# Fill-slot placement reworked to a per-pair work budget, with the next row's x transposes and layernorm moved earlier in the steady iteration

A Trainium2 kernel in raw Bass, reviewed for correctness before it was run.

## The reference

~~~python
import numpy as np
import jax
import jax.numpy as jnp
def _softmax(x, axis=-1):
    return jax.nn.softmax(x, axis=axis)
def _gelu(x):
    return jax.nn.gelu(x, approximate=True)
def _silu(x):
    return jax.nn.silu(x)
def _sigmoid(x):
    return jax.nn.sigmoid(x)
def _layernorm(x, axis=-1, eps=1e-05):
    m = jnp.mean(x, axis=axis, keepdims=True)
    v = jnp.var(x, axis=axis, keepdims=True)
    return (x - m) / jnp.sqrt(v + eps)
def _scatter_add(tgt, idx, src, axis=0):
    return tgt.at[idx].add(src)
def _segment_sum(src, seg, n):
    return jax.ops.segment_sum(src, seg, n)
kernel_name = 'mk_sandwich_d1_jaxref_r4_19d24e'
def setup_inputs(seed: int=0):
    np.random.seed(seed)
    _w = jnp.asarray
    def _L0_attn_setup():
        import jax, jax.numpy as jnp
        import numpy as np
        D_MODEL = 256
        D_STATE = 16
        EXPAND = 2
        D_CONV = 4
        D_INNER = D_MODEL * EXPAND
        DT_RANK = 64
        BATCH = 2
        SEQLEN = 512
        def _causal_conv_silu(x, w, b):
            K = w.shape[-1]
            xc = jnp.transpose(x, (0, 2, 1))
            xc = jnp.pad(xc, ((0, 0), (0, 0), (K - 1, 0)))
            y = jax.lax.conv_general_dilated(xc, w, (1,), 'VALID', dimension_numbers=('NCH', 'OIH', 'NCH'), feature_group_count=w.shape[0])
            y = y + b[None, :, None]
            return jax.nn.silu(jnp.transpose(y, (0, 2, 1)))
        def _ssm_scan(x, dt, A, Bm, Cm, D, z):
            def step(h, inp):
                x_t, dt_t, B_t, C_t = inp
                dA = jnp.exp(dt_t[:, :, None] * A[None])
                h = dA * h + (dt_t * x_t)[:, :, None] * B_t[:, None, :]
                y = jnp.einsum('bdn,bn->bd', h, C_t) + D * x_t
                return (h, y)
            Bz, L, Di = x.shape
            h0 = jnp.zeros((Bz, Di, A.shape[1]), x.dtype)
            xs = (x.swapaxes(0, 1), dt.swapaxes(0, 1), Bm.swapaxes(0, 1), Cm.swapaxes(0, 1))
            _, ys = jax.lax.scan(step, h0, xs)
            return ys.swapaxes(0, 1) * jax.nn.silu(z)
        def _branch(x_in, z, conv_w, conv_b, xp_w, dt_w, dt_b, A_log, Dp):
            xc = _causal_conv_silu(x_in, conv_w, conv_b)
            proj = xc @ xp_w.T
            dt, Bm, Cm = jnp.split(proj, [DT_RANK, DT_RANK + D_STATE], axis=-1)
            dt = jax.nn.softplus(dt @ dt_w.T + dt_b)
            return _ssm_scan(xc, dt, -jnp.exp(A_log), Bm, Cm, Dp, z)
        key = jax.random.key(seed)
        ks = jax.random.split(key, 16)
        s = 0.02
        inp = {'u': jax.random.normal(ks[0], (BATCH, SEQLEN, D_MODEL), jnp.float32), 'in_proj_w': jax.random.normal(ks[1], (2 * D_INNER, D_MODEL), jnp.float32) * s, 'out_proj_w': jax.random.normal(ks[2], (D_MODEL, D_INNER), jnp.float32) * s, 'fwd_conv_w': jax.random.normal(ks[3], (D_INNER, 1, D_CONV), jnp.float32) * 0.1, 'fwd_conv_b': jax.random.normal(ks[4], (D_INNER,), jnp.float32) * 0.01, 'fwd_x_proj_w': jax.random.normal(ks[5], (DT_RANK + 2 * D_STATE, D_INNER), jnp.float32) * s, 'fwd_dt_w': jax.random.normal(ks[6], (D_INNER, DT_RANK), jnp.float32) * s, 'fwd_dt_b': jax.random.normal(ks[7], (D_INNER,), jnp.float32) * 0.01, 'fwd_A_log': jnp.tile(jnp.log(jnp.arange(1, D_STATE + 1, dtype=jnp.float32)), (D_INNER, 1)), 'fwd_D': jnp.ones((D_INNER,), jnp.float32), 'bwd_conv_w': jax.random.normal(ks[8], (D_INNER, 1, D_CONV), jnp.float32) * 0.1, 'bwd_conv_b': jax.random.normal(ks[9], (D_INNER,), jnp.float32) * 0.01, 'bwd_x_proj_w': jax.random.normal(ks[10], (DT_RANK + 2 * D_STATE, D_INNER), jnp.float32) * s, 'bwd_dt_w': jax.random.normal(ks[11], (D_INNER, DT_RANK), jnp.float32) * s, 'bwd_dt_b': jax.random.normal(ks[12], (D_INNER,), jnp.float32) * 0.01, 'bwd_A_log': jnp.tile(jnp.log(jnp.arange(1, D_STATE + 1, dtype=jnp.float32)), (D_INNER, 1)), 'bwd_D': jnp.ones((D_INNER,), jnp.float32)}
        return inp
    _L0_attn_in = _L0_attn_setup()
    def _L0_ffn_setup():
        import jax, jax.numpy as jnp
        import numpy as np
        DIM = 256
        HIDDEN = 768
        SCALE = 1.0 / 127.0
        def _dequant(w_int, dtype):
            return w_int.astype(dtype) * jnp.asarray(SCALE, dtype)
        key = jax.random.key(seed)
        k_x, k_g, k_u, k_d = jax.random.split(key, 4)
        x = jax.random.normal(k_x, (4, 512, DIM), dtype=jnp.float32)
        w_gate = jax.random.randint(k_g, (HIDDEN, DIM), -127, 128, dtype=jnp.int32)
        w_up = jax.random.randint(k_u, (HIDDEN, DIM), -127, 128, dtype=jnp.int32)
        w_down = jax.random.randint(k_d, (DIM, HIDDEN), -127, 128, dtype=jnp.int32)
        return {'x': x, 'w_gate': w_gate, 'w_up': w_up, 'w_down': w_down}
    _L0_ffn_in = _L0_ffn_setup()
    _d = {'L0_attn_u': _L0_attn_in['u'], 'L0_attn_in_proj_w': _L0_attn_in['in_proj_w'], 'L0_attn_out_proj_w': _L0_attn_in['out_proj_w'], 'L0_attn_fwd_conv_w': _L0_attn_in['fwd_conv_w'], 'L0_attn_fwd_conv_b': _L0_attn_in['fwd_conv_b'], 'L0_attn_fwd_x_proj_w': _L0_attn_in['fwd_x_proj_w'], 'L0_attn_fwd_dt_w': _L0_attn_in['fwd_dt_w'], 'L0_attn_fwd_dt_b': _L0_attn_in['fwd_dt_b'], 'L0_attn_fwd_A_log': _L0_attn_in['fwd_A_log'], 'L0_attn_fwd_D': _L0_attn_in['fwd_D'], 'L0_attn_bwd_conv_w': _L0_attn_in['bwd_conv_w'], 'L0_attn_bwd_conv_b': _L0_attn_in['bwd_conv_b'], 'L0_attn_bwd_x_proj_w': _L0_attn_in['bwd_x_proj_w'], 'L0_attn_bwd_dt_w': _L0_attn_in['bwd_dt_w'], 'L0_attn_bwd_dt_b': _L0_attn_in['bwd_dt_b'], 'L0_attn_bwd_A_log': _L0_attn_in['bwd_A_log'], 'L0_attn_bwd_D': _L0_attn_in['bwd_D'], 'L0_ffn_w_gate': _L0_ffn_in['w_gate'], 'L0_ffn_w_up': _L0_ffn_in['w_up'], 'L0_ffn_w_down': _L0_ffn_in['w_down']}
    _x0 = _d['L0_attn_u']
    _d['L0_attn_u'] = jax.random.normal(jax.random.fold_in(jax.random.key(seed), 1), (8, 512, 256), dtype=_x0.dtype)
    del _x0
    return _d
def reference(L0_attn_u, L0_attn_in_proj_w, L0_attn_out_proj_w, L0_attn_fwd_conv_w, L0_attn_fwd_conv_b, L0_attn_fwd_x_proj_w, L0_attn_fwd_dt_w, L0_attn_fwd_dt_b, L0_attn_fwd_A_log, L0_attn_fwd_D, L0_attn_bwd_conv_w, L0_attn_bwd_conv_b, L0_attn_bwd_x_proj_w, L0_attn_bwd_dt_w, L0_attn_bwd_dt_b, L0_attn_bwd_A_log, L0_attn_bwd_D, L0_ffn_w_gate, L0_ffn_w_up, L0_ffn_w_down):
    def _L0_attn_ref(u, in_proj_w, out_proj_w, fwd_conv_w, fwd_conv_b, fwd_x_proj_w, fwd_dt_w, fwd_dt_b, fwd_A_log, fwd_D, bwd_conv_w, bwd_conv_b, bwd_x_proj_w, bwd_dt_w, bwd_dt_b, bwd_A_log, bwd_D):
        import jax, jax.numpy as jnp
        import numpy as np
        D_MODEL = 256
        D_STATE = 16
        EXPAND = 2
        D_CONV = 4
        D_INNER = D_MODEL * EXPAND
        DT_RANK = 64
        BATCH = 2
        SEQLEN = 512
        def _causal_conv_silu(x, w, b):
            K = w.shape[-1]
            xc = jnp.transpose(x, (0, 2, 1))
            xc = jnp.pad(xc, ((0, 0), (0, 0), (K - 1, 0)))
            y = jax.lax.conv_general_dilated(xc, w, (1,), 'VALID', dimension_numbers=('NCH', 'OIH', 'NCH'), feature_group_count=w.shape[0])
            y = y + b[None, :, None]
            return jax.nn.silu(jnp.transpose(y, (0, 2, 1)))
        def _ssm_scan(x, dt, A, Bm, Cm, D, z):
            def step(h, inp):
                x_t, dt_t, B_t, C_t = inp
                dA = jnp.exp(dt_t[:, :, None] * A[None])
                h = dA * h + (dt_t * x_t)[:, :, None] * B_t[:, None, :]
                y = jnp.einsum('bdn,bn->bd', h, C_t) + D * x_t
                return (h, y)
            Bz, L, Di = x.shape
            h0 = jnp.zeros((Bz, Di, A.shape[1]), x.dtype)
            xs = (x.swapaxes(0, 1), dt.swapaxes(0, 1), Bm.swapaxes(0, 1), Cm.swapaxes(0, 1))
            _, ys = jax.lax.scan(step, h0, xs)
            return ys.swapaxes(0, 1) * jax.nn.silu(z)
        def _branch(x_in, z, conv_w, conv_b, xp_w, dt_w, dt_b, A_log, Dp):
            xc = _causal_conv_silu(x_in, conv_w, conv_b)
            proj = xc @ xp_w.T
            dt, Bm, Cm = jnp.split(proj, [DT_RANK, DT_RANK + D_STATE], axis=-1)
            dt = jax.nn.softplus(dt @ dt_w.T + dt_b)
            return _ssm_scan(xc, dt, -jnp.exp(A_log), Bm, Cm, Dp, z)
        xz = u @ in_proj_w.T
        x_in, z = jnp.split(xz, 2, axis=-1)
        y_fwd = _branch(x_in, z, fwd_conv_w, fwd_conv_b, fwd_x_proj_w, fwd_dt_w, fwd_dt_b, fwd_A_log, fwd_D)
        x_flip, z_flip = (x_in[:, ::-1, :], z[:, ::-1, :])
        y_bwd = _branch(x_flip, z_flip, bwd_conv_w, bwd_conv_b, bwd_x_proj_w, bwd_dt_w, bwd_dt_b, bwd_A_log, bwd_D)[:, ::-1, :]
        return (y_fwd + y_bwd) @ out_proj_w.T
    def _L0_ffn_ref(x, w_gate, w_up, w_down):
        import jax, jax.numpy as jnp
        import numpy as np
        DIM = 256
        HIDDEN = 768
        SCALE = 1.0 / 127.0
        def _dequant(w_int, dtype):
            return w_int.astype(dtype) * jnp.asarray(SCALE, dtype)
        wg = _dequant(w_gate, x.dtype)
        wu = _dequant(w_up, x.dtype)
        wd = _dequant(w_down, x.dtype)
        gate = jnp.einsum('bsd,hd->bsh', x, wg)
        up = jnp.einsum('bsd,hd->bsh', x, wu)
        h = jax.nn.silu(gate) * up
        return jnp.einsum('bsh,dh->bsd', h, wd)
    x = L0_attn_u
    x = x + _layernorm(_L0_attn_ref(_layernorm(x, axis=-1), L0_attn_in_proj_w, L0_attn_out_proj_w, L0_attn_fwd_conv_w, L0_attn_fwd_conv_b, L0_attn_fwd_x_proj_w, L0_attn_fwd_dt_w, L0_attn_fwd_dt_b, L0_attn_fwd_A_log, L0_attn_fwd_D, L0_attn_bwd_conv_w, L0_attn_bwd_conv_b, L0_attn_bwd_x_proj_w, L0_attn_bwd_dt_w, L0_attn_bwd_dt_b, L0_attn_bwd_A_log, L0_attn_bwd_D), axis=-1)
    x = x + _layernorm(_L0_ffn_ref(_layernorm(x, axis=-1), L0_ffn_w_gate, L0_ffn_w_up, L0_ffn_w_down), axis=-1)
    return x
_drawn_inputs = setup_inputs
def setup_inputs(seed=0):
    import zlib
    import numpy as np
    out = dict(_drawn_inputs(seed))
    spreads = {'L0_attn_fwd_D': (1.0, 0.2), 'L0_attn_bwd_D': (1.0, 0.2)}
    factors = {'L0_attn_fwd_x_proj_w': 27.996,
     'L0_attn_fwd_dt_w': 64.0,
     'L0_attn_fwd_dt_b': 64.0,
     'L0_attn_fwd_A_log': 64.0,
     'L0_attn_bwd_x_proj_w': 27.859,
     'L0_attn_bwd_dt_w': 64.0,
     'L0_attn_bwd_dt_b': 64.0,
     'L0_attn_bwd_A_log': 64.0}
    for name, (base, spread) in spreads.items():
        noise = np.random.default_rng([zlib.crc32(name.encode()), seed]).standard_normal(out[name].shape)
        drawn = base * np.exp(spread * noise) if base else spread * noise
        out[name] = jnp.asarray(drawn.astype(out[name].dtype))
    for name, factor in factors.items():
        out[name] = (out[name] * factor).astype(out[name].dtype)
    return out
~~~

## The kernel before

This version passed the check below.

Parts that the change does not touch are left out, as marked.

~~~python
from contextlib import ExitStack
import concourse.bass as bass
from concourse import mybir
F32 = mybir.dt.float32
I32 = mybir.dt.int32
ALU = mybir.AluOpType
ACT = mybir.ActivationFunctionType
P = 128
BATCH, L, D_MODEL = 8, 512, 256
D_INNER, N_STATE, DT_RANK, D_CONV = 512, 16, 64, 4
HIDDEN = 768
J = D_INNER // P
K_MODEL = D_MODEL // P
T = L // P
H = HIDDEN // P
PROJ = DT_RANK + 2 * N_STATE
BIAS_ROW = PROJ
PAD = D_CONV - 1
STEPS = 2 * N_STATE
SLOTS = STEPS * J
RING = 4
BEHIND = 0
GATE_SLOT = J + BEHIND - 1
SLOT_WORK = 1.2
DT_GAP = 6
NORM_GAP = {"norm_x1": (2, 3), "norm_in": (2, 3)}
LN_EPS = 1e-5
SCALE = 1.0 / 127.0
A_LOG_MAX = 84.0
TAIL, HERE, NEXT = -1, 0, 1
WORK = {"dt_bwd": (1, 1), "dt_fwd": (1, 1), "gated_t": (.5, 1), "out_proj": (4, 4), "z": (2, 2), "x1_t": (.5, 1),
        "gate_proj": (2, 2), "up_proj": (2, 2), "down_proj": (6, 6), "x_t": (.5, 1), "in_proj": (2, 2),
        "conv_fwd": (4, 4), "conv_bwd": (4, 4), "x_proj": (4, 4), "c_t": (.5, 1), "d_term": (2, 2)}
def several(name, whose, args, first=0):
    return [(name, k, whose, first) for k in args]
START = (
    [("norm_in", 0, HERE, 0)] + several("x_t", HERE, range(K_MODEL))
    + [(name, j, HERE, 0) for j in range(J) for name in ("in_proj", "conv_fwd")]
    + [("x_proj", 0, HERE, 0)] + several("dt_fwd", HERE, [0]) + [("c_t", 0, HERE, 0)] + several("dt_fwd", HERE, range(1, J)))
FIRST_ONLY = (
    several("conv_bwd", HERE, range(J), 2) + [("x_proj", 1, HERE, 0), ("c_t", 1, HERE, 0)]
    + [x for k in (0, 2) for x in several("dt_bwd", HERE, [k]) + several("d_term", HERE, [k]) + several("z", HERE, [k, k + 1])
       + several("dt_bwd", HERE, [k + 1]) + several("d_term", HERE, [k + 1])] + [("norm_in", 0, NEXT, 0)])
OTHERS_ONLY = (
    several("d_term", HERE, range(2, T)) + [("gate", 0, TAIL, GATE_SLOT)] + several("gated_t", TAIL, range(J), GATE_SLOT + 2)
    + [("out_proj", 0, TAIL, 0), ("x_proj", 1, HERE, 0), ("out_proj", 1, TAIL, 0), ("norm_x1", 0, TAIL, 0)]
    + several("z", HERE, range(T)) + [("c_t", 1, HERE, 0), ("dt_bwd", 0, HERE, 0)] + several("x1_t", TAIL, range(K_MODEL))
    + several("gate_proj", TAIL, range(0, 2)) + several("up_proj", TAIL, range(0, 2)) + [("dt_bwd", 1, HERE, 0)]
    + several("gate_proj", TAIL, range(2, 4)) + several("up_proj", TAIL, range(2, 4)) + [("dt_bwd", 2, HERE, 0)]
    + several("gate_proj", TAIL, range(4, 6)) + several("up_proj", TAIL, range(4, 6)) + [("norm_in", 0, NEXT, 0)]
    + [("dt_bwd", 3, HERE, 0)] + several("down_proj", TAIL, range(2)))
AFTER = (
    several("x_t", NEXT, range(K_MODEL)) + several("in_proj", NEXT, range(J)) + several("conv_fwd", NEXT, range(J))
    + [("x_proj", 0, NEXT, 0)] + [(name, j, NEXT, 0) for j in range(J) for name in ("dt_fwd", "conv_bwd")]
    + [("c_t", 0, NEXT, 0)] + several("d_term", NEXT, range(0, 2)))
LAGS = {
    "sp": {"": (4, {"gate": 0, "z": 0, "down_proj": 6})},
    "act": {"": (4, {})},
    "dve": {"stats": (0, {}), "": (2, {"gate": 0, "up_proj": 0})},
    "pool": {"sum": (6, {}), "dt": (8, {}), "": (10, {})},
}
PAIRED = {("z", k, HERE): ("z", k + 1, HERE) for k in range(0, T, 2)}
PAIRED |= {("conv_fwd", j, NEXT): ("conv_fwd", j + 1, NEXT) for j in range(0, J, 2)}
PAIRED |= {("conv_bwd", j, HERE): ("conv_bwd", j + 1, HERE) for j in range(0, J, 2)}
PAIRED |= {("gate_proj", i, TAIL): ("gate_proj", i + 1, TAIL) for i in range(0, H, 2)}
ON_VECTOR = ("out_proj", "down_proj", "up_proj")
LAYERNORMS = ("in", "attn", "x1", "ffn")
STATS = ("norm_in", "norm_x1", "out_proj", "down_proj")
def needs(name, arg):
    return {
        "in_proj": [("x_t", k) for k in range(K_MODEL)],
        "conv_fwd": [("in_proj", arg)], "conv_bwd": [("in_proj", arg)],
        "x_proj": [("conv_bwd" if arg else "conv_fwd", j) for j in range(J)],
        "c_t": [("x_proj", arg)], "dt_fwd": [("x_proj", 0)], "dt_bwd": [("x_proj", 1)],
        "d_term": [("conv_bwd", j) for j in range(J)],
        "out_proj": [("gated_t", k) for k in range(J)],
        "gate_proj": [("x1_t", k) for k in range(K_MODEL)],
        "down_proj": [("up_proj", i) for i in range(H)],
    }.get(name, [])
def place(order, on_vector):
    out, fills, done, last_dt, ready = [], [], 0.0, -DT_GAP, 0
    last = {}
    for name, arg, whose, first in order:
        if name not in WORK:
            slot = max(first, out[-1][0] + NORM_GAP[name][0] if name in NORM_GAP else 0)
            ready = slot + NORM_GAP.get(name, (0, 0))[1]
            last[name, arg, whose] = slot
            out.append((slot, name, arg, whose, 0))
            continue
        work, chunks = WORK[name]
        if name in ("x1_t", "x_t"):
            first = max(first, ready)
        if name in ("dt_fwd", "dt_bwd"):
            first = max(first, last_dt + DT_GAP)
        for use in fills[-2:-1] + [x for x in last if x[:2] in needs(name, arg) and x[2] == whose]:
            lag, by_name = LAGS["dve"][""] if use[0] in on_vector else (0, {})
            first = max(first, last[PAIRED.get(use, use)] + by_name.get(use[0], lag) + 1)
        for chunk in range(chunks):
            done = max(done, first * SLOT_WORK)
            slot = int(done / SLOT_WORK + 1e-6) // 2 * 2 + 1
            out.append((slot, name, arg, whose, chunk))
            done += work / chunks
        last[name, arg, whose] = slot
        fills.append((name, arg, whose))
        if name in ("dt_fwd", "dt_bwd"):
            last_dt = slot
    assert out[-1][0] < SLOTS, out[-1]
    lists = {"pe": sorted(out, key=lambda x: x[0])}
    for engine, lags in LAGS.items():
        mine = []
        for name, arg, whose in last:
            slot = last[PAIRED.get((name, arg, whose), (name, arg, whose)) if engine == "act" else (name, arg, whose)]
            for part, (lag, by_name) in lags.items():
                if part and name not in (STATS if part == "stats" else ("dt_fwd", "dt_bwd")):
                    continue
                mine.append((min((slot + by_name.get(name, lag)) // 2 * 2 + 1, SLOTS - 1), name, arg, whose, part))
        lists[engine] = sorted(mine, key=lambda x: x[0])
    return lists
def in_order(order):
    lists = {"pe": [(0, name, arg, whose, chunk) for name, arg, whose, _ in order for chunk in range(WORK.get(name, (0, 1))[1])]}
    for engine, lags in LAGS.items():
        lists[engine] = [(0, name, arg, whose, part) for name, arg, whose, _ in order for part in lags if not part or name in (STATS if part == "stats" else ("dt_fwd", "dt_bwd"))]
    return lists
STARTING = in_order(START)
FIRST = place(FIRST_ONLY + AFTER, (*ON_VECTOR, "d_term"))
OTHER = place(OTHERS_ONLY + AFTER, ON_VECTOR)
ENDING = in_order([x for x in OTHERS_ONLY if x[2] == TAIL])
def fill_numbers():
    order = [(0, x) for x in STARTING["pe"]]
    for it in range(BATCH):
        order += [(it + x[3], x) for x in (OTHER if it else FIRST)["pe"] if it + x[3] < BATCH]
    order += [(BATCH - 1, x) for x in ENDING["pe"]]
    fills = [(row, *x[1:3]) for row, x in order if x[1] in WORK and x[4] == 0]
    assert len(set(fills)) == len(fills)
    return {x: n for n, x in enumerate(fills)}
FILL_NUMBERS = fill_numbers()
PER_ITERATION = len([x for x in OTHER["pe"] if x[1] in WORK and x[4] == 0])
assert PER_ITERATION % 2 == 0
class Row:
    def __init__(self, number, i=None, step=0):
        self.number, self.i, self.step = number, i, step
        self.parity = number % 2
    def __add__(self, n):
        return Row(self.number + n, self.i, self.step)
    def count(self, per, more):
        fixed = per * self.number + more
        if self.i is None:
            return fixed if fixed > 0 else None
        return self.i * (per * self.step) + fixed
    def first(self):
        return self.i is None and self.number == 0
    def last(self):
        return self.i is None and self.number == BATCH - 1
    def index(self):
        return self.number if self.i is None else self.i * self.step + self.number
class Fill:
    def __init__(self, row, name, arg):
        self.row = row
        self.number = FILL_NUMBERS[row.number, name, arg]
        self.bank = self.number % 2
    def later(self, per_iteration):
        return 0 if self.row.i is None else self.row.i * (per_iteration * self.row.step)
    def filled(self):
        return self.later(PER_ITERATION) + (self.number + 1)
    def emptied(self, after=1):
        half = self.number // 2 + after
        return self.later(PER_ITERATION // 2) + half if half > 0 else None
def wait(eng, semaphore, value):
    if value is not None:
        eng.wait_ge(semaphore, value)
def walk(eng, engine, unit, piece, drain):
    def iteration(row, lists, following):
        for slot in range(SLOTS):
            unit(row, slot)
            for _, name, arg, whose, part in (x for x in lists[engine] if x[0] == slot):
                if whose != NEXT or following:
                    piece(row + whose, name, arg, part)
    def pieces(row, lists):
        for _, name, arg, _, part in lists[engine]:
            piece(row, name, arg, part)
    pieces(Row(0), STARTING)
    iteration(Row(0), FIRST, True)
    with eng.Fori(0, (BATCH - 2) // 2) as i:
        iteration(Row(1, i, 2), OTHER, True)
        iteration(Row(2, i, 2), OTHER, True)
    iteration(Row(BATCH - 1), OTHER, False)
    drain(Row(BATCH - 1))
    pieces(Row(BATCH - 1), ENDING)
def build(nc, a, out):
    ctx = ExitStack()
    with ctx:
        def sb(name, shape, dt=F32):
            return ctx.enter_context(nc.sbuf_tensor(name, shape, dt))
        def sem(name):
            return ctx.enter_context(nc.semaphore(name))
        decay = ctx.enter_context(nc.psum_tensor("decay", [P, RING, L], F32))
        h_t = ctx.enter_context(nc.psum_tensor("h_t", [P, 2, D_INNER], F32))
        banks = ctx.enter_context(nc.psum_tensor("banks", [P, 2, 512], F32))
        w_in = sb("w_in", [P, K_MODEL, 2 * D_INNER])
        w_conv = sb("w_conv", [P, 2, J, D_CONV])
        b_conv = sb("b_conv", [P, 2, J])
        conv_diag = sb("conv_diag", [P, 2, J, D_CONV, P])
        w_skip = sb("w_skip", [P, 2, J])
        skip_diag = sb("skip_diag", [P, 2, J, P])
        w_xproj = sb("w_xproj", [P, 2, J, PROJ])
        w_dt = sb("w_dt", [PROJ + 1, 2, D_INNER])
        a_neg = sb("a_neg", [P, 2, J, N_STATE])
        w_out = sb("w_out", [P, J, D_MODEL])
        w_gate = sb("w_gate", [P, K_MODEL, HIDDEN])
        w_up = sb("w_up", [P, K_MODEL, HIDDEN])
        w_down = sb("w_down", [P, H, D_MODEL])
        ident = sb("ident", [P, P])
        eps = sb("eps", [P, 1])
        marker = sb("marker", [P, 1])
        x = sb("x", [P, T, D_MODEL])
        x1 = sb("x1", [P, T, D_MODEL])
        normed_t = sb("normed_t", [P, K_MODEL, L])
        stats = sb("stats", [P, T, 6])
        mean_vars = {k: sb(f"mean_var_{k}", [P, T, 2]) for k in LAYERNORMS}
        log_vars = {k: sb(f"log_var_{k}", [P, T]) for k in LAYERNORMS}
        rstds = {k: sb(f"rstd_{k}", [P, T]) for k in LAYERNORMS}
        shifts = sb("shifts", [P, T])
        x_in = sb("x_in", [P, J, L + 2 * PAD])
        xc = sb("xc", [P, 2, J, L])
        proj = sb("proj", [PROJ + 1, 2, L])
        c_nat = sb("c_nat", [P, 2, 2, T, N_STATE])
        sp_e = sb("sp_e", [P, L])
        sp_log = sb("sp_log", [P, L])
        sp_w = sb("sp_w", [P, L])
        sp_relu = sb("sp_relu", [P, L])
        dt = sb("dt", [P, 2, J, L])
        dtx = sb("dtx", [P, 2, J, L])
        b_wide = sb("b_wide", [P, RING, L])
        drive = sb("drive", [P, RING, L])
        h = sb("h", [P, 2, J, L])
        acc = sb("acc", [P, 2, T, D_INNER])
        z = sb("z", [P, T, D_INNER])
        hidden = sb("hidden", [P, H, L])
        gated_t = hidden[:, 0:J, :]
        normed = hidden[:, J:H, :].rearrange("p i (t d) -> p (i t) d", d=D_MODEL)
        gate_i32 = acc[:, :, :, :].rearrange("p a t d -> p (a t d)")[:, 0:K_MODEL * HIDDEN].bitcast(I32)
        up_i32 = acc[:, :, :, :].rearrange("p a t d -> p (a t d)")[:, K_MODEL * HIDDEN:2 * K_MODEL * HIDDEN].bitcast(I32)
        down_i32 = hidden[:, :, :].rearrange("p a b -> p (a b)")[:, 0:H * D_MODEL].bitcast(I32)
        b_rows = nc.dram_tensor("b_rows", (2, 2, N_STATE, L), F32, kind="Internal").ap()
        w_in_loaded, w_conv_loaded, w_rest_loaded, w_int_loaded = map(sem, ("w_in_loaded", "w_conv_loaded", "w_rest_loaded", "w_int_loaded"))
        ident_zeroed, ident_made, consts_made = map(sem, ("ident_zeroed", "ident_made", "consts_made"))
        rows_made, diag_made = map(sem, ("rows_made", "diag_made"))
        a_min, a_exp, a_made, int_cast = map(sem, ("a_min", "a_exp", "a_made", "int_cast"))
        x_loaded, x1_loaded, out_stored = map(sem, ("x_loaded", "x1_loaded", "out_stored"))
        decay_made, drive_made, scan_made = map(sem, ("decay_made", "drive_made", "scan_made"))
        reset_made = sem("reset_made")
        h_t_made, acc_made = map(sem, ("h_t_made", "acc_made"))
        b_wide_loaded = [sem(f"b_wide_loaded{k}") for k in range(RING)]
        b_stored = [sem(f"b_stored{r}") for r in range(2)]
        bank_filled = sem("bank_filled")
        bank_emptied = [sem(f"bank_emptied{k}") for k in range(2)]
        correction_made, exp_made, log_made, one_plus_made = map(sem, ("correction_made", "exp_made", "log_made", "one_plus_made"))
        softplus_summed, dt_made, dtx_made = map(sem, ("softplus_summed", "dt_made", "dtx_made"))
        gated = sem("gated")
        sig_made = sem("sig_made")
        ln = {k: {e: sem(f"ln_{k}_{e}") for e in ("stats", "mean", "log", "rstd", "normed", "shift", "added")} for k in LAYERNORMS}
        BANK = lambda f: banks[:, f.bank, :]
        def emptied(eng, row, *needs, free=None):
            for k in range(2):
                uses = [f for f in (Fill(row, name, arg) for name, arg in needs) if f.bank == k]
                if free is not None and free.bank == k:
                    wait(eng, bank_emptied[k], free.emptied(after=0))
                elif uses:
                    eng.wait_ge(bank_emptied[k], max(uses, key=lambda f: f.number).emptied())
        block = ctx.enter_context(nc.Block())
        @block.sync
        def _(sp):
            def load_x(row):
                number = row.index()
                if not row.first():
                    sp.wait_ge(bank_filled, Fill(row + -1, "x_t", K_MODEL - 1).filled())
                sp.dma_start(x[:, :, :], a["u"][bass.ds(number, 1)].rearrange("b (t p) d -> p (b t) d", p=P)).then_inc(x_loaded, 16)
            def load_x1(row):
                number = row.index()
                wait(sp, out_stored, row.count(32, 0))
                sp.dma_start(x1[:, :, :], a["u"][bass.ds(number, 1)].rearrange("b (t p) d -> p (b t) d", p=P)).then_inc(x1_loaded, 16)
            def load_b(row, step):
                r, n = divmod(step, N_STATE)
                if n == 0 and row.i is None:
                    sp.wait_ge(b_stored[r], row.count(16, 16))
                wait(sp, drive_made, row.count(SLOTS, J * (step - RING + 1)))
                sp.dma_start(b_wide[:, step % RING, :], b_rows[row.parity, r, n:n + 1, :].partition_broadcast(P)
                             ).then_inc(b_wide_loaded[step % RING], 16)
            sp.dma_start(x[:, :, :], a["u"][0:1].rearrange("b (t p) d -> p (b t) d", p=P)).then_inc(x_loaded, 16)
            sp.dma_start(w_in[:, :, :], a["in_proj_w"].rearrange("(k p) n -> p k n", p=P)).then_inc(w_in_loaded, 16)
            for r, d in enumerate(("fwd", "bwd")):
                sp.dma_start(w_xproj[:, r, :, :], a[f"{d}_x_proj_w"].rearrange("(j p) n -> p j n", p=P)).then_inc(w_rest_loaded, 16)
                sp.dma_start(w_dt[0:DT_RANK, r, :], a[f"{d}_dt_w"]).then_inc(w_rest_loaded, 16)
                sp.dma_start(w_dt[BIAS_ROW:BIAS_ROW + 1, r, :], a[f"{d}_dt_b"].rearrange("(o n) -> o n", o=1)).then_inc(w_rest_loaded, 16)
            sp.dma_start(w_out[:, :, :], a["out_proj_w"].rearrange("(j p) n -> p j n", p=P)).then_inc(w_rest_loaded, 16)
            def unit(row, slot):
                step, j = divmod(slot, J)
                if j == 0 and step == 0:
                    load_b(row, 0)
                    load_b(row, 1)
                    load_b(row, 2)
                if j == 0 and step + 3 < STEPS:
                    load_b(row, step + 3)
            def piece(row, name, arg, part):
# ... lines 305 to 311 left out
                if name == "z" and arg == 0 and not row.last():
                    load_x(row + 1)
                if name == "down_proj":
                    number = row.index()
                    sp.wait_ge(ln["ffn"]["added"], row.count(2, arg + 1))
# ... lines 317 to 321 left out
        def _(pool):
# ... lines 323 to 346 left out
            def piece(row, name, arg, part):
                if name not in ("dt_fwd", "dt_bwd"):
                    return
                r = int(name == "dt_bwd")
                made = row.count(2 * J, J * r + arg + 1)
                if part == "sum":
# ... lines 353 to 365 left out
        def _(act):
            for r, d in enumerate(("fwd", "bwd")):
# ... lines 368 to 370 left out
                act.dma_start(a_neg[:, r, :, :], a[f"{d}_A_log"].rearrange("(j p) n -> p j n", p=P)).then_inc(w_conv_loaded, 16)
            act.dma_start(gate_i32.rearrange("p (k n) -> p k n", k=K_MODEL), a["w_gate"].rearrange("(k p) n -> p k n", p=P)).then_inc(w_int_loaded, 16)
            act.dma_start(up_i32.rearrange("p (k n) -> p k n", k=K_MODEL), a["w_up"].rearrange("(k p) n -> p k n", p=P)).then_inc(w_int_loaded, 16)
            act.dma_start(down_i32.rearrange("p (i n) -> p i n", i=H), a["w_down"].rearrange("(i p) n -> p i n", p=P)).then_inc(w_int_loaded, 16)
            act.wait_ge(consts_made, 1)
# ... lines 376 to 405 left out
            def piece(row, name, arg, part):
                if name in ("norm_in", "norm_x1"):
                    rstd_of(name[5:], row.count(1, 1), slice(0, T))
                elif name in ("out_proj", "down_proj"):
                    rstd_of("attn" if name == "out_proj" else "ffn", row.count(2, arg + 1), slice(2 * arg, 2 * arg + 2))
                elif name in ("x_t", "x1_t"):
                    f, done = read_bank(row, name, arg)
                    act.activation(normed_t[:, arg, :], BANK(f), ACT.Copy).then_inc(done, 1)
                elif name == "in_proj":
                    f, done = read_bank(row, name, arg)
                    act.activation(x_in[:, arg, PAD:PAD + L], BANK(f), ACT.Copy).then_inc(done, 1)
                elif name in ("conv_fwd", "conv_bwd"):
                    r = int(name == "conv_bwd")
                    use_table("silu")
                    wait(act, dtx_made, row.count(2 * J, -J + J * r))
                    f, done = read_bank(row, name, arg)
                    act.activation(xc[:, r, arg, :], BANK(f), ACT.Silu, bias=b_conv[:, r, arg:arg + 1]).then_inc(done, 1)
                elif name == "x_proj":
                    wait(act, b_stored[arg], row.count(16, 0))
                    f, done = read_bank(row, name, arg)
                    act.activation(proj[0:PROJ, arg, :], banks[0:PROJ, f.bank, :], ACT.Copy).then_inc(done, 1)
                elif name == "c_t":
                    wait(act, acc_made, row.count(SLOTS, -SLOTS))
                    f, done = read_bank(row, name, arg)
                    act.activation(c_nat[:, row.parity, arg, :, :],
                                   banks[:, f.bank, 0:T * PROJ].rearrange("p (t c) -> p t c", t=T)[:, :, DT_RANK + N_STATE:PROJ],
                                   ACT.Copy).then_inc(done, 1)
                elif name == "d_term" and not row.first():
                    f, done = read_bank(row, name, arg)
                    act.activation(acc[:, row.parity, arg, :], BANK(f), ACT.Copy).then_inc(done, 1)
                elif name in ("dt_fwd", "dt_bwd"):
                    r = int(name == "dt_bwd")
                    made = row.count(2 * J, J * r + arg + 1)
                    use_table("exp")
                    wait(act, dt_made, row.count(2 * J, J * r + arg))
                    f, done = read_bank(row, name, arg)
                    act.activation(sp_relu[:, :], BANK(f), ACT.Relu)
                    act.activation(sp_e[:, :], BANK(f), ACT.Abs).then_inc(done, 1)
                    act.wait_ge(done, f.emptied())
                    act.activation(sp_e[:, :], sp_e[:, :], ACT.Exp, scale=-1.0).then_inc(exp_made, 1)
                    act.wait_ge(exp_made, made)
                    act.activation(sp_w[:, :], sp_e[:, :], ACT.Copy, bias=1.0).then_inc(one_plus_made, 1)
                    act.activation(sp_log[:, :], sp_e[:, :], ACT.Ln, bias=1.0).then_inc(log_made, 1)
                elif name == "z":
                    wait(act, gated, row.count(T, 0))
                    use_table("silu")
                    f, done = read_bank(row, name, arg)
                    act.activation(z[:, arg, :], BANK(f), ACT.Silu).then_inc(done, 1)
                elif name == "gated_t":
                    f, done = read_bank(row, name, arg)
                    act.activation(gated_t[:, arg, :], BANK(f), ACT.Copy).then_inc(done, 1)
                elif name == "gate_proj":
                    use_table("silu")
                    f, done = read_bank(row, name, arg)
                    act.activation(hidden[:, arg, :], BANK(f), ACT.Silu, scale=SCALE).then_inc(done, 1)
            walk(act, "act", unit, piece, lambda row: None)
        @block.tensor
        def _(pe):
# ... lines 464 to 470 left out
            def unit(row, slot):
                step, j = divmod(slot, J)
                if step:
                    transpose_step(row, step - 1, j)
                elif not row.first():
                    transpose_step(row + -1, STEPS - 1, j)
            def drain(row):
# ... lines 478 to 483 left out
            def piece(row, name, arg, chunk):
                if name not in WORK:
                    return
                chunks = WORK[name][1]
                f = Fill(row, name, arg)
                if chunk == 0:
                    emptied(pe, row, *needs(name, arg), free=f)
                    if row.first() and name == "conv_fwd":
                        pe.wait_ge(diag_made, 1)
                    if row.first() and name == "x_proj":
                        pe.wait_ge(w_rest_loaded, 16 * 7)
                def products(pairs, into=None, span=None):
                    into = BANK(f) if into is None else into
                    lo, hi = span or (0, len(pairs))
                    for k in range(lo, hi):
                        last = pe.matmul(into, *pairs[k], start=(k == 0), stop=(k == len(pairs) - 1))
                    return last
                def share(n):
                    return chunk * n // chunks, (chunk + 1) * n // chunks
                if name in ("x_t", "x1_t"):
                    pe.wait_ge(ln["in" if name == "x_t" else "x1"]["normed"], row.count(1, 1))
                    source = x if name == "x_t" else normed
                    for t in range(T):
                        last = pe.transpose(banks[:, f.bank, t * P:(t + 1) * P], source[:, t, arg * P:(arg + 1) * P], ident[:, :])
                elif name == "in_proj":
                    last = products([(w_in[:, k, arg * P:(arg + 1) * P], normed_t[:, k, :]) for k in range(K_MODEL)], span=share(K_MODEL))
                elif name in ("conv_fwd", "conv_bwd"):
                    taps = x_in[:, arg, :]
                    last = products([(conv_diag[:, 0, arg, tap, :], taps[:, tap:tap + L]) if name == "conv_fwd" else
                                     (conv_diag[:, 1, arg, tap, :], taps[:, 2 * PAD - tap:2 * PAD - tap + L])
                                     for tap in range(D_CONV)], span=share(D_CONV))
                elif name == "x_proj":
                    last = products([(w_xproj[:, arg, j, :], xc[:, arg, j, :]) for j in range(J)], banks[0:PROJ, f.bank, :], share(J))
                elif name == "c_t":
                    for t in range(T):
                        last = pe.transpose(banks[:, f.bank, t * PROJ:(t + 1) * PROJ], proj[0:PROJ, arg, t * P:(t + 1) * P], ident[0:PROJ, 0:PROJ])
                elif name in ("dt_fwd", "dt_bwd"):
                    r = int(name == "dt_bwd")
                    last = products([(w_dt[:, r, arg * P:(arg + 1) * P], proj[:, r, :])])
                elif name == "d_term":
                    for j in range(*share(J)):
                        last = products([(xc[:, r, j, arg * P:(arg + 1) * P], skip_diag[:, r, j, :]) for r in range(2)],
                                        banks[:, f.bank, j * P:(j + 1) * P])
                elif name == "z":
                    last = products([(normed_t[:, k, arg * P:(arg + 1) * P], w_in[:, k, D_INNER:2 * D_INNER]) for k in range(K_MODEL)], span=share(K_MODEL))
                elif name == "gated_t":
                    pe.wait_ge(gated, row.count(T, T))
                    for t in range(T):
                        last = pe.transpose(banks[:, f.bank, t * P:(t + 1) * P], acc[:, row.parity, t, arg * P:(arg + 1) * P], ident[:, :])
                elif name in ("gate_proj", "up_proj"):
                    w = w_gate if name == "gate_proj" else w_up
                    last = products([(w[:, k, arg * P:(arg + 1) * P], normed_t[:, k, :]) for k in range(K_MODEL)], span=share(K_MODEL))
                elif name in ("out_proj", "down_proj"):
                    source, w, n = (gated_t, w_out, J) if name == "out_proj" else (hidden, w_down, H)
                    lo, hi = share(2 * n)
                    for k in range(2):
                        t, span = 2 * arg + k, (max(lo - k * n, 0), min(hi - k * n, n))
                        if span[0] < span[1]:
                            last = products([(source[:, i, t * P:(t + 1) * P], w[:, i, :]) for i in range(n)],
                                            banks[:, f.bank, k * D_MODEL:(k + 1) * D_MODEL], span)
                if chunk == chunks - 1:
                    last.then_inc(bank_filled, 1)
            walk(pe, "pe", unit, piece, drain)
        @block.vector
        def _(dve):
            dve.memset(proj[BIAS_ROW:BIAS_ROW + 1, :, :], 1.0)
            dve.memset(w_dt[DT_RANK:PROJ, :, :], 0.0).then_inc(rows_made, 1)
            dve.wait_ge(w_conv_loaded, 16 * 8)
            dve.tensor_scalar(a_neg[:, :, :, :], a_neg[:, :, :, :], A_LOG_MAX, None, ALU.min).then_inc(a_min, 1)
            def weights():
                dve.wait_ge(ident_made, 1)
# ... lines 555 to 567 left out
            def scan(row, slot):
# ... lines 569 to 572 left out
                if n == 0:
                    first = 0 if r == 0 else L - 1
                    dve.memset(decay[:, bank:bank + 2, first:first + 1], 0.0).then_inc(reset_made, 1)
                    dve.wait_ge(reset_made, row.count(J, (J * r + j) // 2 + 1))
                dve.wait_ge(drive_made, row.count(SLOTS, slot + 2))
# ... lines 578 to 584 left out
            def accumulate(row, step, t):
                r, n = divmod(step, N_STATE)
                number = J * step + t
                if row.first():
                    first_row_sums[0] = number + 1
                    if number == 0:
                        dve.wait_ge(int_cast, 1)
                if n == 0:
                    emptied(dve, row, ("c_t", r), *([("d_term", t)] if step == 0 and not row.first() else []))
                dve.wait_ge(h_t_made, row.count(SLOTS, number + 1))
                summed, c = acc[:, row.parity, t, :], c_nat[:, row.parity, r, t, n:n + 1]
                if step == 0 and row.first():
                    dve.tensor_scalar(summed, h_t[:, number % 2, :], c, None, ALU.mult).then_inc(acc_made, 1)
                    return
# ... lines 599 to 602 left out
            def unit(row, slot):
# ... lines 604 to 606 left out
                if step >= 0:
                    accumulate(row, step, t)
                elif not row.first():
                    accumulate(row + -1, STEPS + step, t)
            def drain(row):
# ... lines 612 to 627 left out
            def piece(row, name, arg, part):
                if name == "norm_in":
                    if part == "stats":
                        dve.wait_ge(x_loaded, row.count(16, 16))
# ... lines 632 to 635 left out
                    if row.i is None and row.number == 0:
                        weights()
                elif name == "d_term" and row.first():
                    f = Fill(row, name, arg)
                    dve.wait_ge(bank_filled, f.filled())
                    dve.wait_ge(acc_made, first_row_sums[0])
                    dve.tensor_tensor(acc[:, 0, arg, :], acc[:, 0, arg, :], BANK(f), ALU.add).then_inc(bank_emptied[f.bank], 1)
                    dve.wait_ge(bank_emptied[f.bank], f.emptied())
                elif name in ("dt_fwd", "dt_bwd"):
                    r = int(name == "dt_bwd")
                    made = row.count(2 * J, J * r + arg + 1)
                    dve.wait_ge(one_plus_made, made)
                    dve.scalar_tensor_tensor(out=sp_w[:, :], in0=sp_w[:, :], scalar=1.0, in1=sp_e[:, :], op0=ALU.subtract, op1=ALU.subtract
                                             ).then_inc(correction_made, 1)
                elif name == "gate":
                    emptied(dve, row, *[("z", t) for t in range(T)])
                    dve.wait_ge(acc_made, row.count(SLOTS, SLOTS))
                    for t in range(T):
                        dve.tensor_tensor(acc[:, row.parity, t, :], acc[:, row.parity, t, :], z[:, t, :], ALU.mult).then_inc(gated, 1)
                elif name in ("out_proj", "down_proj"):
                    kind = "attn" if name == "out_proj" else "ffn"
                    count = row.count(2, arg + 1)
# ... lines 658 to 678 left out
                elif name == "norm_x1":
# ... lines 680 to 683 left out
                    normalise("x1", row.count(1, 1), x1, normed).then_inc(ln["x1"]["normed"], 1)
                elif name == "up_proj":
                    f = Fill(row, name, arg)
                    dve.wait_ge(bank_filled, f.filled())
                    emptied(dve, row, ("gate_proj", arg))
                    dve.scalar_tensor_tensor(out=hidden[:, arg, :], in0=BANK(f), scalar=SCALE * SCALE, in1=hidden[:, arg, :],
                                             op0=ALU.mult, op1=ALU.mult).then_inc(bank_emptied[f.bank], 1)
            walk(dve, "dve", unit, piece, drain)
_NAMES = {
# ... lines 693 to 699 left out
_TRANSPOSED = ("in_proj_w", "out_proj_w", "fwd_x_proj_w", "bwd_x_proj_w", "fwd_dt_w", "bwd_dt_w", "w_gate", "w_up", "w_down")
_CHANNELS = ("fwd_conv_w", "fwd_conv_b", "fwd_D", "bwd_conv_w", "bwd_conv_b", "bwd_D")
def kernel(**inputs):
# ... lines 703 to 708 left out
    for name, given in _NAMES.items():
# ... lines 710 to 716 left out
        args[name] = nc.dram_tensor(f"in_{name}", v.shape, _mybir.dt.from_np(v.dtype), kind="ExternalInput").ap()
    out = nc.dram_tensor("out", (BATCH, L, D_MODEL), _mybir.dt.float32, kind="ExternalOutput").ap()
# ... lines 719 to 722 left out
~~~

## The change

The change replaces the fractional `SLOT_WORK` clock in `place` with a budget of `PAIR_WORK` matmul units for every two slots, of which at most `CARRIED` may be saved for the next pair. This spreads the tensor-engine fills more evenly between the scan transposes. In the steady iteration, `norm_in` for the next row moves ahead of the last two `up_proj` fills, and both `x_t` fills move ahead of `dt_bwd` 3 and `down_proj`. The next row's normalised input is then ready well before `in_proj` needs it.

~~~diff
--- before.py
+++ after.py
@@ -20,9 +20,10 @@
 SLOTS = STEPS * J
 RING = 4
 BEHIND = 0
 GATE_SLOT = J + BEHIND - 1
-SLOT_WORK = 1.2
+PAIR_WORK = 2
+CARRIED = 1
 DT_GAP = 6
 NORM_GAP = {"norm_x1": (2, 3), "norm_in": (2, 3)}
 LN_EPS = 1e-5
 SCALE = 1.0 / 127.0
@@ -39,19 +40,20 @@
     + [("x_proj", 0, HERE, 0)] + several("dt_fwd", HERE, [0]) + [("c_t", 0, HERE, 0)] + several("dt_fwd", HERE, range(1, J)))
 FIRST_ONLY = (
     several("conv_bwd", HERE, range(J), 2) + [("x_proj", 1, HERE, 0), ("c_t", 1, HERE, 0)]
     + [x for k in (0, 2) for x in several("dt_bwd", HERE, [k]) + several("d_term", HERE, [k]) + several("z", HERE, [k, k + 1])
-       + several("dt_bwd", HERE, [k + 1]) + several("d_term", HERE, [k + 1])] + [("norm_in", 0, NEXT, 0)])
+       + several("dt_bwd", HERE, [k + 1]) + several("d_term", HERE, [k + 1])] + [("norm_in", 0, NEXT, 0)]
+    + several("x_t", NEXT, range(K_MODEL)))
 OTHERS_ONLY = (
     several("d_term", HERE, range(2, T)) + [("gate", 0, TAIL, GATE_SLOT)] + several("gated_t", TAIL, range(J), GATE_SLOT + 2)
     + [("out_proj", 0, TAIL, 0), ("x_proj", 1, HERE, 0), ("out_proj", 1, TAIL, 0), ("norm_x1", 0, TAIL, 0)]
     + several("z", HERE, range(T)) + [("c_t", 1, HERE, 0), ("dt_bwd", 0, HERE, 0)] + several("x1_t", TAIL, range(K_MODEL))
     + several("gate_proj", TAIL, range(0, 2)) + several("up_proj", TAIL, range(0, 2)) + [("dt_bwd", 1, HERE, 0)]
     + several("gate_proj", TAIL, range(2, 4)) + several("up_proj", TAIL, range(2, 4)) + [("dt_bwd", 2, HERE, 0)]
-    + several("gate_proj", TAIL, range(4, 6)) + several("up_proj", TAIL, range(4, 6)) + [("norm_in", 0, NEXT, 0)]
-    + [("dt_bwd", 3, HERE, 0)] + several("down_proj", TAIL, range(2)))
+    + several("gate_proj", TAIL, range(4, 6)) + [("norm_in", 0, NEXT, 0)] + several("up_proj", TAIL, range(4, 6))
+    + several("x_t", NEXT, range(K_MODEL)) + [("dt_bwd", 3, HERE, 0)] + several("down_proj", TAIL, range(2)))
 AFTER = (
-    several("x_t", NEXT, range(K_MODEL)) + several("in_proj", NEXT, range(J)) + several("conv_fwd", NEXT, range(J))
+    several("in_proj", NEXT, range(J)) + several("conv_fwd", NEXT, range(J))
     + [("x_proj", 0, NEXT, 0)] + [(name, j, NEXT, 0) for j in range(J) for name in ("dt_fwd", "conv_bwd")]
     + [("c_t", 0, NEXT, 0)] + several("d_term", NEXT, range(0, 2)))
 LAGS = {
     "sp": {"": (4, {"gate": 0, "z": 0, "down_proj": 6})},
@@ -77,9 +79,9 @@
         "gate_proj": [("x1_t", k) for k in range(K_MODEL)],
         "down_proj": [("up_proj", i) for i in range(H)],
     }.get(name, [])
 def place(order, on_vector):
-    out, fills, done, last_dt, ready = [], [], 0.0, -DT_GAP, 0
+    out, fills, slot_now, room, last_dt, ready = [], [], 1, PAIR_WORK, -DT_GAP, 0
     last = {}
     for name, arg, whose, first in order:
         if name not in WORK:
             slot = max(first, out[-1][0] + NORM_GAP[name][0] if name in NORM_GAP else 0)
@@ -95,12 +97,13 @@
         for use in fills[-2:-1] + [x for x in last if x[:2] in needs(name, arg) and x[2] == whose]:
             lag, by_name = LAGS["dve"][""] if use[0] in on_vector else (0, {})
             first = max(first, last[PAIRED.get(use, use)] + by_name.get(use[0], lag) + 1)
         for chunk in range(chunks):
-            done = max(done, first * SLOT_WORK)
-            slot = int(done / SLOT_WORK + 1e-6) // 2 * 2 + 1
+            while first > slot_now or work / chunks > room:
+                slot_now, room = slot_now + 2, PAIR_WORK + min(room, CARRIED)
+            room -= work / chunks
+            slot = slot_now
             out.append((slot, name, arg, whose, chunk))
-            done += work / chunks
         last[name, arg, whose] = slot
         fills.append((name, arg, whose))
         if name in ("dt_fwd", "dt_bwd"):
             last_dt = slot
~~~

## The check

The check is the build for the chip, then a run in the instruction-level simulator with its race detector on. The run must end, and the outputs must be finite and agree with the reference within bounds. The ways it can end:

A. it passes
B. a data race: two accesses to the same memory (SBUF, PSUM or DRAM) that nothing orders, a PSUM bank conflict among them
C. a semaphore race: a wait that different increments can meet, or an increment or clear that is not ordered with a wait and can change what the wait sees
D. deadlock or hang: instructions wait on each other for ever, whether the build finds the cycle, the simulator stops, or the run times out
E. NaN or inf turns up in an output or on the way
F. wrong values: finite, but they differ from the reference by more than the check allows
G. a read of memory that was never written or still holds another tile's data, or an access out of bounds
H. the build refuses the kernel: no space, an operand or instruction that the hardware rules do not allow, or a check of the builder such as low-precision accumulation
I. the chip stops the program with an error

## The review, before the run

**Buffers touched by the new order.**
- `normed_t`: ACT's `x_t` copy waits for the `x_t` fill through `read_bank`. PE issues that fill after `up_proj` 5, and matmuls complete in order, so the last reader has finished. `z` of the same row still comes before `x1_t`. Safe.
- `x`: `norm_in` waits `x_loaded`. The reload waits on the `x_t` fill of the row before. Safe.
- `stats`, `shifts`: on DVE, `norm_in` still precedes both `down_proj` pieces. Safe.
- `ENDING` keeps only TAIL entries, so the NEXT `x_t` entries drop out. The last iteration skips them in both `walk` and `fill_numbers`.

**Fill numbers.** In OTHER, `x_t` is now three fills earlier relative to the iteration's end. FIRST keeps its old order. For `Row(1, i, 2)` with i ≥ 1, `load_x` therefore waits three fills too many, up to `down_proj` 1 of the previous iteration. That is late but harmless. `in_proj` uses rows 2 and 3, which are exactly one period apart. `PER_ITERATION` is unchanged, so bank parity holds.

**Capacity.** OTHER carries 121 units against 128. Tracing `place` to the end puts `d_term` 1 in slot 127, so `assert out[-1][0] < SLOTS` holds.

**Per-engine order against the scan.** This is the place that deserves the least trust. The backward half starts at slot 64, and slot 67 is step 16, j = 3. It needs `dt` and `dtx` of `dt_bwd` 3. `place` has no deadline for this; it only pushes work later.

Old placement:
- `up_proj` 5 ends in slot 53 and `dt_bwd` 3 goes in slot 53.
- Its Pool parts (lags 6, 8, 10) fall in slots 59, 61 and 63, just before the backward half.

New placement, traced through `place`:
- `out_proj` 1 ends at 19, `z` 3 at 27, and `dt_bwd` 0 is at 29.
- `dt_bwd` 1 is at 39 and `dt_bwd` 2 at 49.
- `gate_proj` 5 ends at 53, so `norm_in` takes 55 and `ready` = 58.
- `up_proj` 4 and 5 end at 55 and 57. Both `x_t` go in 59, forced by `first = max(first, ready)`.
- `dt_bwd` 3 has `x_t` 0 two fills before it, so `first` = 60 and it lands in slot 61.
- Its engine slots are DVE 63, ACT 65, and Pool "sum" 67, "dt" 69, "" 71.

`walk` runs `unit(row, slot)` before that slot's pieces. Pool therefore reaches the drive for slot 67, which consumes `dtx[:, 1, 3, :]`, before all three of its own parts that produce it. The Pool unit's body is not shown. The Trainium skill's GPSIMD Engine Reference says that program order on Pool does not by itself order reads after writes across cores. The rest of this kernel also guards same-engine dependences with semaphores. A `dtx_made` wait before the first backward drive is therefore expected.

With that wait, Pool blocks on an increment that is later in its own stream. ACT's decay for slot 67 needs `dt_made` from Pool slot 69. DVE at slot 66 waits `drive_made` up to `slot + 2`, which is slot 67's drive. PE then starves. Nothing can break the cycle.

This is not a near miss. Work up to `gate_proj` 5 is 50.5 units at about one per slot. Even ideal packing leaves `x_t` near 55 and `dt_bwd` 3 near 57, and its last Pool part at 67 would still follow unit 67.

FIRST is unaffected: `dt_bwd` 3 lands in slot 43 and its Pool parts end at 53. Row 0 completes, and the stall comes in row 1, the first loop trip.

If the Pool unit had no such wait, it would use the previous row's `dtx`, giving a race or wrong values. That is the remaining alternative.

**Numerics.** No arithmetic changed. PSUM bank hand-over still goes through `bank_filled` and `bank_emptied`.

Chances: A 5%, B 4%, C 1%, D 85%, E 0.5%, F 3%, G 0.5%, H 1%, I 0%.

Forecast: D

## The result

The version deadlocked.

~~~text
DeadlockException: Deadlock detected!
simulate(): machine quiescent with 6 timeline(s) still parked — deadlock:
  core 0 I-10592: parked on SemWait { wait: SyncWait { sync_type: semaphore, id: 116, ant_name: Some("decay_made"), wait_mode: sem_ge_reg, wait_value: None, wait_reg: Some("DVE_tmp_10589") }, receive_overhead_ns: 7 }
  core 0 I-10594: parked on DeviceAcquire { device: Engine { engine: DVE, component: WAIT_STAGE }, role: OTHER, parts: DeviceParts { mask: 65535, mode: 0 } }
  core 0 I-1063: parked on SemWait { wait: SyncWait { sync_type: semaphore, id: 137, ant_name: Some("dtx_made"), wait_mode: sem_ge_reg, wait_value: None, wait_reg: Some("Pool_tmp_1060") }, receive_overhead_ns: 8 }
  core 0 I-253: parked on SemWait { wait: SyncWait { sync_type: semaphore, id: 117, ant_name: Some("drive_made"), wait_mode: sem_ge_reg, wait_value: None, wait_reg: Some("SP_tmp_250") }, receive_overhead_ns: 0 }
  core 0 I-2774: parked on SemWait { wait: SyncWait { sync_type: semaphore, id: 136, ant_name: Some("dt_made"), wait_mode: sem_ge_reg, wait_value: None, wait_reg: Some("Activation_tmp_2763") }, receive_overhead_ns: 4 }
  core 0 I-6073: parked on SemWait { wait: SyncWait { sync_type: semaphore, id: 118, ant_name: Some("scan_made"), wait_mode: sem_ge_reg, wait_value: None, wait_reg: Some("PE_tmp_6069") }, receive_overhead_ns: 12 }
  Core 0: PL waits for an instruction of its own.
  The program has branches, so an instruction said to be still to come may never run.
  Core 0: PL is stuck at I-1063 (EventSemaphore, just before kernel.py:348): dtx_made (Sem137) is 15 and must be >= 16. PL I-968 (TensorTensor, kernel.py:366) adds 1 on each pass of its loop, and PL is stuck in that loop at I-1063; 19 more instructions would add to it.
  Core 0: DVE is stuck at I-10592 (Memset, kernel.py:578): decay_made (Sem116) is 195 and must be >= 196. ACT I-2363 (Activation, kernel.py:397) adds 1 on each pass of its loop, and ACT is stuck in that loop at I-2774; 383 more instructions would add to it.
  Core 0: SP is stuck at I-253 (DMACopy, kernel.py:290): drive_made (Sem117) is 194 and must be >= 196. PL I-867 (TensorTensor, kernel.py:348) adds 2 on each pass of its loop, and PL is stuck in that loop at I-1063; 191 more instructions would add to it.
  Core 0: ACT is stuck at I-2774 (EventSemaphore, just before kernel.py:397): dt_made (Sem136) is 15 and must be >= 16. PL I-961 (TensorTensor, kernel.py:362) adds 1 on each pass of its loop, and PL is stuck in that loop at I-1063; 19 more instructions would add to it.
[cut]
~~~

## The repair

A later version passed the same check. Against the failing version:

~~~diff
--- before.py
+++ after.py
@@ -17,19 +17,19 @@
 BIAS_ROW = PROJ
 PAD = D_CONV - 1
 STEPS = 2 * N_STATE
 SLOTS = STEPS * J
 RING = 4
 BEHIND = 0
 GATE_SLOT = J + BEHIND - 1
 PAIR_WORK = 2
 CARRIED = 1
-DT_GAP = 6
+DT_GAP = 4
 NORM_GAP = {"norm_x1": (2, 3), "norm_in": (2, 3)}
 LN_EPS = 1e-5
 SCALE = 1.0 / 127.0
 A_LOG_MAX = 84.0
 TAIL, HERE, NEXT = -1, 0, 1
 WORK = {"dt_bwd": (1, 1), "dt_fwd": (1, 1), "gated_t": (.5, 1), "out_proj": (4, 4), "z": (2, 2), "x1_t": (.5, 1),
         "gate_proj": (2, 2), "up_proj": (2, 2), "down_proj": (6, 6), "x_t": (.5, 1), "in_proj": (2, 2),
         "conv_fwd": (4, 4), "conv_bwd": (4, 4), "x_proj": (4, 4), "c_t": (.5, 1), "d_term": (2, 2)}
 def several(name, whose, args, first=0):
@@ -43,20 +43,20 @@
     + [x for k in (0, 2) for x in several("dt_bwd", HERE, [k]) + several("d_term", HERE, [k]) + several("z", HERE, [k, k + 1])
        + several("dt_bwd", HERE, [k + 1]) + several("d_term", HERE, [k + 1])] + [("norm_in", 0, NEXT, 0)]
     + several("x_t", NEXT, range(K_MODEL)))
 OTHERS_ONLY = (
     several("d_term", HERE, range(2, T)) + [("gate", 0, TAIL, GATE_SLOT)] + several("gated_t", TAIL, range(J), GATE_SLOT + 2)
     + [("out_proj", 0, TAIL, 0), ("x_proj", 1, HERE, 0), ("out_proj", 1, TAIL, 0), ("norm_x1", 0, TAIL, 0)]
     + several("z", HERE, range(T)) + [("c_t", 1, HERE, 0), ("dt_bwd", 0, HERE, 0)] + several("x1_t", TAIL, range(K_MODEL))
     + several("gate_proj", TAIL, range(0, 2)) + several("up_proj", TAIL, range(0, 2)) + [("dt_bwd", 1, HERE, 0)]
     + several("gate_proj", TAIL, range(2, 4)) + several("up_proj", TAIL, range(2, 4)) + [("dt_bwd", 2, HERE, 0)]
-    + several("gate_proj", TAIL, range(4, 6)) + [("norm_in", 0, NEXT, 0)] + several("up_proj", TAIL, range(4, 6))
-    + several("x_t", NEXT, range(K_MODEL)) + [("dt_bwd", 3, HERE, 0)] + several("down_proj", TAIL, range(2)))
+    + several("gate_proj", TAIL, range(4, 6)) + [("dt_bwd", 3, HERE, 0), ("norm_in", 0, NEXT, 0)] + several("up_proj", TAIL, range(4, 6))
+    + several("x_t", NEXT, range(K_MODEL)) + several("down_proj", TAIL, range(2)))
 AFTER = (
     several("in_proj", NEXT, range(J)) + several("conv_fwd", NEXT, range(J))
     + [("x_proj", 0, NEXT, 0)] + [(name, j, NEXT, 0) for j in range(J) for name in ("dt_fwd", "conv_bwd")]
     + [("c_t", 0, NEXT, 0)] + several("d_term", NEXT, range(0, 2)))
 LAGS = {
     "sp": {"": (4, {"gate": 0, "z": 0, "down_proj": 6})},
     "act": {"": (4, {})},
     "dve": {"stats": (0, {}), "": (2, {"gate": 0, "up_proj": 0})},
     "pool": {"sum": (6, {}), "dt": (8, {}), "": (10, {})},
~~~

## Which parts matter

Each of these was run through the same check:

- only the part of the repair at lines 26 to 26 (from `DT_GAP = 6`) of the failing version: deadlocked, as before
- only the part of the repair at lines 52 to 53 (from `+ several("gate_proj", TAIL, range(4, 6)) + [("norm_in", 0, NEXT, 0)] `) of the failing version: was refused by the build ("AssertionError: (129, 'd_term', 1, 1, 1) /   line 129, in <module>: OTHER = place(OTHERS_ONLY + AFTER, ON_VECTOR) /   line 110, in place: assert out[-1][0] < SLOTS, out[-1]")

## Why

**The lines.** `walk` runs `unit(row, slot)` and then the pieces of that slot, so each engine's program is fixed by the slots that `place` hands out. `place` only moves work later. It has no deadline tying `dt_bwd` 3 to the backward scan, which starts at slot 64. Two edits pushed it:
- the new budget (`PAIR_WORK`, `CARRIED`);
- the order `several("x_t", NEXT, range(K_MODEL)) + [("dt_bwd", 3, HERE, 0)]`.

**Placement in OTHER.**
- `gate_proj` 5 ends at 53, so `norm_in` is at 55 and `ready` is 58.
- `up_proj` 4 and 5 end at 55 and 57, and both `x_t` land in 59.
- `x_t` 0 sits two fills before `dt_bwd` 3, so `first` becomes 60 and `dt_bwd` 3 lands in 61.
- Pool lags of 6, 8 and 10 put its parts in 67 ("sum"), 69 ("dt") and 71 ("").

The passing version placed it in 53, with Pool parts at 59, 61 and 63.

**The message.** Row 0 adds 8 to `dtx_made`, and `dt_bwd` 3 of row 1 gives count 8 + 8 = 16. `drive_made` is 194 = 128 + 66, so the next drive pair covers slots 66 and 67 of row 1, the first loop trip.

In Pool's code order the waiter comes first: the drive for that pair, which needs `dtx_made` >= 16. The holder comes later in the same stream: the `dt_bwd` 3 parts at slots 69 and 71. Pool therefore waits for itself, as "PL waits for an instruction of its own" says.

The others follow:
- ACT has made 195 = 128 + 67 decays and needs `dt_made` 16, from Pool's later "dt" part.
- DVE needs `decay_made` 196, the decay of slot 67.
- SP needs `drive_made` 196, for `load_b` of step 20.
- PE waits on `scan_made`.

**The repair.** The order change at lines 52–53 removes the cycle. With `dt_bwd` 3 straight after `gate_proj` 5, its limits are `gate_proj` 5 at 53 plus 1 and `dt_bwd` 2 at 49 plus the gap. Either gap gives slot 55. The Pool parts then fall in 61, 63 and 65, before unit 66. This is a cure: the producer now precedes the consumer in Pool's program.

`DT_GAP = 4` alone does not touch the fault. `x_t` 0 still forces slot 61, and that run deadlocked as before.

The gap is needed to fit. The new order moves `norm_in` to 57, `ready` to 60, `x_t` to 61 and the end of `down_proj` 1 from 71 to 73. With a gap of 6, the four `dt_fwd` take 103, 109, 115 and 121, and the last chunk of `d_term` 1 reaches 129. That is the refused build, `(129, 'd_term', 1, 1, 1)`. With a gap of 4 they take 103, 107, 111 and 117, and `d_term` 1 ends at 125.

**Share of each edit (not run).** By the same arithmetic, the new budget with the old order puts `dt_bwd` 3 in 57, and so does the old budget with the new order. The dtx part would then be in 67, after unit 67. The new order alone appears to be enough.

**Not settled.** Pool's `unit` body is left out, so whether the pair is issued at slot 66 or 67, and how late the dtx part may come, is not shown. 65 passed and 71 hung. The tool names I-968 and I-961 as instructions that add in the loop, among others. It does not say which piece each belongs to. The repaired schedule still has no check on this deadline.

## On a chip

It would hang on a chip too: the wait stands, in Pool's own program, ahead of the increment it needs, and the Trainium skill's "PSUM — Partial Sum Buffer" page describes the GpSimd queue as strict FIFO. "Debugging Trainium Hangs" lists an unsatisfiable set of semaphore waits as a cause of kernel hangs. No chip run is shown.

## The review in hindsight

The review was right. The deciding step was to run `place` by hand to `dt_bwd` 3 at slot 61, add the Pool lags to get 67, 69 and 71, and set those against the first use of `dtx` for j = 3. It then noted that `walk` runs `unit(row, slot)` before the pieces, which turns a late slot into a wait on the engine's own later work.

The `dtx_made` wait was inferred, since Pool's unit is left out, and the tool confirmed it. Row 1 as the place of the stall and ACT's need for `dt_made` were also confirmed. The capacity trace, with `d_term` 1 in slot 127, was exact, and explains why moving `dt_bwd` 3 without the smaller gap overflowed by one pair.

One detail differs. The review had DVE held by `drive_made`, but the run parked it on `decay_made`, at the memset that stands earlier in `scan`. It also spoke of the drive for slot 67, while the counter shows one pair, 66 and 67. Neither changes the cause.

## What to carry to other kernels

When a static schedule is reordered or its pacing changed, recompute the slot of every producer on every engine, lags included, and compare it with the first consumer in the same engine's program. A placer that only enforces "not before" needs an assertion for "not after" as well. Expect a fix that moves one item earlier to push others past the end: here the order change alone failed the slot assertion, and the smaller gap alone left the deadlock.
